# A change to a kernel

A Trainium2 kernel in raw Bass. Each change is traced through the code before it is run; then its result is given, and at the end why.

## The inputs

From the reference program:

~~~python
kernel_name = 'mk_xattn_seq_d4_seqx_r4_85a322'
~~~

The reference program's inputs, by name, type and shape:

~~~text
x: float32 [8, 112, 320]
ctx_2048: float32 [8, 375, 512]
fside_Bx4x4_0: float32 [8, 4, 4]
fside_S_0: float32 [112]
L0_xattn_to_q_w: float32 [320, 320]
L0_xattn_to_k_w: float32 [512, 320]
L0_xattn_to_v_w: float32 [512, 320]
L0_xattn_to_k_object_w: float32 [512, 320]
L0_xattn_to_v_object_w: float32 [512, 320]
L0_xattn_to_k_others_w: float32 [512, 320]
L0_xattn_to_v_others_w: float32 [512, 320]
L0_xattn_to_k_ip_w: float32 [512, 320]
L0_xattn_to_v_ip_w: float32 [512, 320]
L0_xattn_to_out_w: float32 [320, 320]
L0_xattn_to_out_b: float32 [320]
L1_xattn_w_q: float32 [320, 320]
L1_xattn_w_k: float32 [512, 320]
L1_xattn_w_v: float32 [512, 320]
L1_xattn_w_k_ip: float32 [512, 320]
L1_xattn_w_v_ip: float32 [512, 320]
L1_xattn_w_out: float32 [320, 320]
L1_xattn_b_out: float32 [320]
L2_xattn_Wq: float32 [320, 320]
L2_xattn_Wk: float32 [320, 512]
L2_xattn_Wv: float32 [320, 512]
L2_xattn_Wk_ip: float32 [320, 512]
L2_xattn_Wv_ip: float32 [320, 512]
L2_xattn_Wo: float32 [320, 320]
L2_xattn_bo: float32 [320]
L3_xattn_W_q: float32 [320, 320]
L3_xattn_W_k: float32 [512, 320]
L3_xattn_W_v: float32 [512, 320]
L3_xattn_W_k_ip: float32 [512, 320]
L3_xattn_W_v_ip: float32 [512, 320]
L3_xattn_W_out: float32 [320, 320]
L3_xattn_b_out: float32 [320]
~~~

## The kernel

This version passes the check below. Parts that the changes do not touch are left out, as marked.

~~~python
from contextlib import ExitStack
import concourse.bass as bass
from concourse import mybir
F32 = mybir.dt.float32
BF16 = mybir.dt.bfloat16
ACT = mybir.ActivationFunctionType
ALU = mybir.AluOpType
AX = mybir.AxisListType
B, SQ, C, T, CC = 8, 112, 320, 375, 512
H, D = 20, 16
SCALE = D ** -0.5
NEG = -10000.0
EPS = 1e-12
SEM_SCALE = 0.5
TXT = 77
MAIN = [367, 367, 375, 371]
SEGS = [[(0, TXT), (TXT, 367)], [(0, 367)], [(0, TXT), (TXT, 375)], [(0, 371)]]
SMALL = [[0, 1], [2, 3], [], [4]]
QUAD = [0, 1, 2, 3, 3]
NCK = CC // 128
# ... lines 21 to 26 stand in the diff
CHUNKS = GROUPS * NT
VW = 22
BURSTS = [(0, 1), (2, 3), (4,)]
ONE_COL, R_COL, N_COL = 16, 17, 21
KPARTS = [0, 0, 0, 1, 1, 2]
QPARTS = [0, 1, 2, 0, 1, 0]
QORDER = sorted(QPARTS)
PAIRS = 4 * B // 2
TWOS = H // 2
WIDE = 2 * SQ
PROWS = 16 * len(KPARTS)
XROWS = PROWS + 4
# ... lines 39 to 47 stand in the diff
GRAM_W = 371 + 243 + 115
def layer(u):
    return u // B
def batch(u):
    return u % B
def second_half(l):
    return 2 * HALF - MAIN[l]
def rows_of(l, c):
    return min(128, MAIN[l] - 128 * c)
def small_groups(u):
# ... lines 58 to 65 stand in the diff
    return [g in groups for groups in BURSTS].index(True)
def o_uses(u):
    return min(u, L3) * len(BURSTS) + max(0, u - L3) * (GROUPS + 1)
def small_dmas(u):
    return sum(small_groups(v) for v in range(u + 1))
def parts_of(u, p):
    kind, i = PIECES[layer(u)][p]
    return 3 if kind == "K" and i < 2 and len(SEGS[layer(u)]) == 2 else 2
def passes(n, count, columns=128):
    return count * 2 * max(n / 1200, columns / 1200 + 0.005)
def kv_us(u, p, part):
    l = layer(u)
    kind, i = PIECES[l][p]
    t0, t1 = SEGS[l][-1]
    if kind == "K" and i == 2:
        return passes(HALF, 2) + 0.1
    if kind == "K":
        return passes(TXT, NCK) if part == 2 else passes(t1 - t0, 2)
    return passes(T - 128 * i if kind == "G" else C, 2)
def fractions(s):
    steps = []
    if s + 1 < UNITS:
        fill = [(p, part) for p in range(len(PIECES[layer(s + 1)])) for part in range(parts_of(s + 1, p))]
        steps += [(k / len(fill), "kv", s + 1, n) for k, n in enumerate(fill)]
        if s % 2:
            steps += [(0.40 if s < 0 else 0.36, "Q", (s + 1) // 2, 0), (0.42 if s < 0 else 0.41, "Q", (s + 1) // 2, 1)]
    for i, (_, slot) in enumerate(SETUPS):
        if s == slot:
            steps += [(0.66 if i else 0.39, "X", i, 0), (0.76 if i else 0.395, "Xt", i, 0)]
            if i == 0:
# ... lines 96 to 101 stand in the diff
    if 1 <= s <= UNITS:
        u = s - 1
        first, span = 0.14, 0.76
        steps += [(first + span * k / CHUNKS, "b", u, k) for k in range(CHUNKS)]
        for g in range(GROUPS):
            last = first + span * (3 * g + 2) / CHUNKS
            if layer(u) == 3 or g == BURSTS[burst_of(g)][-1]:
                steps.append((last + 0.055, "pv", u, g))
            if layer(u) == 3:
                steps += [(last + 0.056 + 0.03 * i, "g", u, NT * g + i) for i in range(NT)]
        if layer(u) == 3:
            steps.append((0.99, "n", u, GROUPS - 1))
        elif small_groups(u):
            steps.append((0.55, "t", u, 0))
        steps.append((0.995, "H", u, 0))
# ... lines 117 to 124 left out
class Plan:
    ROOM = {"kv": 2, "misc": 1}
    def __init__(self):
        self.steps, self.next, self.chain = {}, {}, {}
        self.takes, self.leaves, self.begin, self.moves = {}, {}, {}, {}
    def add(self, engine, kind, u, n, us, place, after, chain=None, lag=0.15, moves=None):
        key = (engine, kind, u, n)
        chain = (engine, chain or kind)
        after = [a for a in after if a is not None]
# ... lines 134 to 136 left out
        self.steps[key] = (engine, us, lag, place, after)
# ... lines 138 to 140 left out
    def run(self):
        waits = {}
        for key, (_, _, _, _, after) in self.steps.items():
# ... lines 144 to 152 left out
        held, order, mode = {}, {e: [] for e in free}, None
        for key, (engine, _, _, place, _) in self.steps.items():
            if not waits[key]:
                ready[engine].append(key)
        def start(key):
            begin = max(free[key[0]], at[key])
            if key in self.takes:
                begin = max(begin, min(rooms[self.takes[key]]))
            return begin
        while any(ready.values()):
# ... lines 163 to 167 left out
            _, us, lag, _, _ = self.steps[key]
# ... lines 169 to 179 left out
            if key in self.moves:
                queue[e] = max(queue[e], end) + self.moves[key]
                lag = queue[e] + 1.8 - end
            order[e].append((end,) + key[1:])
            if key in self.leaves:
                name, which = held[self.leaves[key]]
                rooms[name][which] = end + lag
            for follower in self.next.get(key, []):
                waits[follower] -= 1
                at[follower] = max(at[follower], end + (lag if follower[0] != key[0] else 0.0))
                if not waits[follower]:
                    ready[follower[0]].append(follower)
        assert sum(len(keys) for keys in order.values()) == len(self.steps), "steps that never begin"
# ... lines 193 to 199 stand in the diff
    place, slots = {}, {}
    now = 0.0
    for s in range(-1, UNITS + 2):
        slots[s] = now
        length = 70.0 if s > L3 else 42.0
        for fraction, kind, u, n in fractions(s):
            place[kind, u, n] = now + fraction * length
        now += length
    def pe(kind, u, n, us, after, lag=0.25):
        return add("PE", kind, u, n, us, place[kind, u, n], after,
                   "late" if kind in ("T", "R") else "values" if kind in ("n", "g") else None, lag)
    def follow(engine, kind, u, n, us, after, chain=None, lag=0.12, then=0.0, moves=None):
        base = max([place.get(a[1:], 0.0) if a[0] == "PE" or a not in plan.steps else plan.steps[a][3]
                    for a in after if a] + [0.0])
        return add(engine, kind, u, n, us, base + then, after, chain, lag, moves)
    def past(engine, kind, u, n=0):
        return (engine, kind, u, n) if (engine, kind, u, n) in plan.steps else None
# ... lines 217 to 219 left out
    def unit_front(u):
        l = layer(u)
        if u < 2:
            context = None
        else:
            p = len(PIECES[layer(u - 2)]) - 1
            context = add("ACT", "L", u, 0, 0.5, slots[u - 2], [("PE", "kv", u - 2, (p, parts_of(u - 2, p) - 1))],
                          moves=3.2)
        if u == 0:
            add("ACT", "Sv", 0, 0, 1.3, 18.0, [("ACT", "q", 0, 5)], moves=4.5)
        weights = past("SP", "W", l) if batch(u) == 0 else None
        packs = []
        for p, (kind, i) in enumerate(PIECES[l]):
            if kind == "K":
                clear = [past("SP", "k", u - 1, (packs_at(u - 1, i), len(KPARTS) - 1)), past("POOL", "k", u - 1, piece_at(u - 1, i))]
            else:
                clear = [past("PE", "pv", u - 3, GROUPS - 1), past("DVE", "o3", u - 3, GROUPS - 1)]
# ... lines 237 to 243 stand in the diff
                    first = last
            plan.takes[first] = "kv"
            wide = HALF if i == 2 else MAIN[l]
            if kind == "K":
                one = follow("ACT", "c", u, p, 0.17 + wide / 1200, [last, past("SP", "k", u - 1, (packs_at(u - 1, i), len(KPARTS) - 1))])
                rest = follow("DVE", "k", u, p, 0.2 + wide / 1050, [one, past("POOL", "k", u - 1, piece_at(u - 1, i))])
                two = follow("ACT", "k", u, p, 0.22 + wide / 1200, [rest])
                three = follow("POOL", "k", u, p, 0.15 + wide / 520 + 0.2 * small_groups(u),
                               [two, past("DVE", "Xt", [0, 1, 1, 2][l]) if batch(u) == 0 and SMALL[l] else None])
                if i:
                    for r in range(len(KPARTS)):
                        packed = follow("SP", "k", u, (p, r), 0.63 * i,
                                        [three, past("PE", "b", u - 3, CHUNKS - 1)], moves=1.1 if i == 1 else 0.6)
                    packs.append(packed)
                plan.leaves[rest] = first
            elif kind == "G":
# ... lines 260 to 267 stand in the diff
                                                        past("SP", "WQ", l), past("SP", "q", u - 1, len(QPARTS) - 1)])
            plan.takes[q] = "misc"
            if u == 0:
                plan.begin[q] = LANDED["q"]
            elif u == 2:
                plan.steps[q][4].append(("ACT", "x", 0, 0))
            one = follow("ACT", "q1", pair, part, [0.5, 0.41][part], [q, past("SP", "q", u - 1, len(QPARTS) - 1)])
            rest = follow("DVE", "q1", pair, part, [0.55, 0.42][part], [one, past("DVE", "q2", pair - 1, part)])
            plan.leaves[rest] = q
            two = follow("ACT", "q2", pair, part, [0.52, 0.42][part], [rest])
            follow("DVE", "q2", pair, part, [0.55, 0.42][part], [two])
        free = past("PE", "b", u - 3, CHUNKS - 1)
        for r, part in enumerate(QORDER):
            made = [("ACT", "q1", pair, 1), ("ACT", "q2", pair, 1), ("DVE", "q2", pair, 1)][part]
            keys = past("SP", "k", u - 1, (piece_at(u - 1, 2), len(KPARTS) - 1)) if u % 2 else None
# ... lines 283 to 293 left out
        plan.takes[m] = "misc"
        one = follow("ACT", "M", u, 0, 0.3, [m, past("ACT", "M2", u - 1)])
        two = follow("DVE", "M", u, 0, 0.3, [one])
        plan.leaves[two] = m
# ... lines 298 to 316 left out
    def unit_back(u):
# ... lines 318 to 326 left out
            ready = follow("POOL", "w", u, 0, 0.9 * small_groups(u), [loaded, past_small("PE", "T", u)], then=6.0)
        values = [("ACT", "v", u, p) for p, (kind, _) in enumerate(PIECES[l]) if kind == "V"][-1]
        for k in range(CHUNKS):
            g, c = k // NT, k % NT
            b = pe("b", u, k, 0.21, [("ACT", "M2", u, 0), ring("b", u * CHUNKS + k - 2),
                                     past("DVE", "H", u - 1) if k == 0 else None,
                                     ("ACT", "X", 0, 1) if u == 0 and k == 0 else None])
            gn = u * GROUPS + g - 3
            freed = None
            if c == 0 and gn >= 0:
                freed = ("PE", "pv", gn // GROUPS, BURSTS[burst_of(gn % GROUPS)][-1]) if gn < L3 * GROUPS else \
                    ("DVE", "z", gn // GROUPS, NT * (gn % GROUPS) + 2)
            e = follow("ACT", "e", u, k, 0.58, [b, freed])
            burst = [g] if l == 3 else BURSTS[burst_of(g)]
            if c < NT - 1 or g < burst[-1]:
                continue
# ... lines 343 to 349 stand in the diff
                    y = pe("g", u, NT * g + i, 0.76 * (i + 1),
                           [pv, past("DVE", "o" if g > 1 else "o3", u if g > 1 else u - 1, g - 1 if g > 1 else GROUPS - 1)])
                    plan.takes[y] = "kv"
                    product = follow("DVE", "z", u, NT * g + i, 0.68,
                                     [y, past("DVE", "o" if g > 1 else "o3", u if g > 1 else u - 1, g - 1 if g > 1 else GROUPS - 1)])
                    plan.leaves[product] = y
                    if i:
                        total = follow("POOL", "z", u, NT * g + i, 1.2, [product])
        last = ("DVE", "o", u, GROUPS - 1)
        if l == 3:
            n = pe("n", u, GROUPS - 1, 0.2, [total, last])
            last = follow("DVE", "o3", u, GROUPS - 1, 0.5, [n], "o")
        heads = pe("H", u, 0, 0.56 * len(SEGS[l]), [last, e])
        final = follow("DVE", "H", u, 0, [3.4, 1.6, 3.4, 2.6][l], [heads, past("PE", "T", u - 1)])
# ... lines 364 to 369 left out
        if small_groups(u):
            t = pe("t", u, 0, 0.25, [("DVE", "h3" if l == 3 else "e", u, 0), past("PE", "T", u - 2)])
            plan.takes[t] = "misc"
            copied = follow("ACT", "t", u, 0, 0.38, [t, past("PE", "T", u - 2)])
            plan.leaves[copied] = t
            added = [copied, ready]
        turned = pe("T", u, 0, 0.68 * (1 + small_groups(u)), [final] + added)
        plan.takes[turned] = "misc"
        pair = u // 2
        copied = follow("ACT", "T", u, 0, 0.48, [turned, past("PE", "R", pair - 1, 1)])
        plan.leaves[copied] = turned
        for part in range(2 if u % 2 else 0):
# ... lines 382 to 387 left out
    def setup(i):
# ... lines 389 to 393 left out
        copied = follow("ACT", "X", i, 0, 0.5, [x, past("SP", "small", i - 1)])
# ... lines 395 to 398 left out
        else:
            x = pe("X", 0, 1, 2.4, [("ACT", "Sv", 0, 0), keys])
            copied = follow("ACT", "X", 0, 1, 0.5, [x])
# ... lines 402 to 409 left out
    for u in range(UNITS):
# ... lines 411 to 416 left out
        if u == 7:
            norms = pe("N", 0, 0, 0.25, [("DVE", "mask", 0, 0), ("PE", "Q", 3, 1)])
# ... lines 419 to 428 left out
        if batch(u) == 3 and u >= 2 * B:
            l = layer(u)
            add("SP", "WO", l, 0, 1.0, slots[u - B] + 22.0, [("PE", "R", ((l - 1) * B - 1) // 2, 1)], "load", 12.0)
# ... lines 432 to 435 left out
    return plan.run()
ORDER, PLACES = make_plan()
TENSOR, SCALAR, VECTOR, POOL, SYNC = [ORDER[e] for e in ("PE", "ACT", "DVE", "POOL", "SP")]
def banks():
    bank, before, held = {}, {}, {}
    for _, kind, u, n in TENSOR:
        if kind == "g" or kind == "kv" and n[1] == 0:
            use = (kind, u, n if kind == "g" else n[0])
            which = PLACES["PE", kind, u, n][1]
            bank[use], before[use], held[which] = which, held.get(which), use
# ... lines 446 to 452 stand in the diff
    with ExitStack() as ctx:
        def sb(name, shape, dt=F32):
            return ctx.enter_context(nc.sbuf_tensor(name, shape, dt))
        def sem(name):
            return ctx.enter_context(nc.semaphore(name))
        WA = {n: sb("wa_" + n, [128, NCK, C]) for n in ("k", "v", "kip", "vip")}
        WB = {n: sb("wb_" + n, [128, NCK, C]) for n in ("k", "v")}
        W = [WA, WB, WA, WB]
        WQ2 = sb("wq", [128, 2, NT, C])
        WO2 = sb("wo", [128, 2, NT, C])
# ... lines 463 to 468 left out
        KP_ALL = sb("k_packed", [128, 3 * H * T], BF16)
        KP = [KP_ALL[:, k * H * T:(k + 1) * H * T].rearrange("p (h t) -> p h t", h=H) for k in range(3)]
        KP32 = KP_ALL[:, 2 * H * T:3 * H * T].bitcast(F32)
        SPARE = [KP32[:, i * NCK * C:(i + 1) * NCK * C].rearrange("p (k c) -> p k c", k=NCK) for i in range(2)]
# ... lines 473 to 477 left out
        VT = [sb(f"v_text{k}", [128, H, VW]) for k in range(3)]
        KC01 = sb("k_parts01", [128, 3, 2, T], BF16)
        KC = [KC01[:, :, 0, :], KC01[:, :, 1, :], sb("k_parts2", [128, 3, HALF + 8], BF16)]
        KR = [sb(f"k_rest{t}", [128, HALF if t == 2 else T]) for t in range(NT)]
        QC = sb("q_parts", [128, 3, 5, SQ], BF16)
# ... lines 483 to 488 stand in the diff
        OTS = sb("o_heads", [128, GROUPS, 2, SQ])
        MX = sb("neg_max", [SQ, 2 * H])
        MP = sb("max_parts", [2 * H, 2, SQ], BF16)
        SM = sb("small_scores", [SQ, 2, H, 4])
        SM3 = [sb(f"small_scores3{p}", [SQ, 1, H, 4]) for p in range(3)]
# ... lines 494 to 500 left out
        QS = sb("sem", [SQ, H, 4])
# ... lines 502 to 505 left out
        OS = sb("o_sum", [SQ, C])
# ... lines 507 to 526 left out
        SEG = sb("segments", [4, T], BF16)
# ... lines 528 to 530 left out
        ST = [bank("scores_t0"), bank("scores_t1")]
        KVB = [bank("kv0"), bank("kv1")]
        OT = bank("o_acc")
        MI = bank("misc")
        w_in = [sem(f"w_in{l}") for l in range(LAYERS)]
        w0_in = {n: sem("w0_in_" + n) for n in WA}
        wq_in = [sem(f"wq_in{l}") for l in range(LAYERS)]
# ... lines 538 to 543 stand in the diff
        zeroed, pads_zeroed, v_pads, seg_ready = sem("zeroed"), sem("pads_zeroed"), sem("v_pads"), sem("seg_ready")
        xs_ready, xs_copied, xt_ready = sem("xs_ready"), sem("xs_copied"), sem("xt_ready")
        ks_rest, ks_ready, vs_stored = sem("ks_rest"), sem("ks_ready"), sem("vs_stored")
        ip_sq, ip_ready, ip_summed, ip_sqrt = sem("ip_sq"), sem("ip_ready"), sem("ip_summed"), sem("ip_sqrt")
        kv_ready = sem("kv_ready")
        k1_ready, k_rest, k2_ready, k3_ready = sem("k1_ready"), sem("k_rest"), sem("k2_ready"), sem("k3_ready")
        v_ready, ones_ready, g_ready = sem("v_ready"), sem("ones_ready"), sem("g_ready")
        q_ready, q1_ready, q_rest = sem("q_ready"), sem("q1_ready"), sem("q_rest")
        q2_ready, q3_ready = sem("q2_ready"), sem("q3_ready")
        k_packed = [sem("k_packed01"), sem("k_packed2")]
        q_packed = [[sem(f"q_packed01_{e}"), sem(f"q_packed2_{e}")] for e in range(2)]
        s_ready, s_used = sem("s_ready"), sem("s_used")
        m_ready, m1_ready, m2_ready, m_packed = sem("m_ready"), sem("m1_ready"), sem("m2_ready"), sem("m_packed")
        st_ready, exp_done, pv_done, ot_used = sem("st_ready"), sem("exp_done"), sem("pv_done"), sem("ot_used")
        gp_ready, z_ready = sem("gp_ready"), sem("z_ready")
        z_pair, z_summed, n_added, o_done = sem("z_pair"), sem("z_summed"), sem("n_added"), sem("o_done")
        sx_ready, se_ready, ps_ready = sem("sx_ready"), sem("se_ready"), sem("ps_ready")
        pst_ready, pst_copied, vr_in, vb_ready = sem("pst_ready"), sem("pst_copied"), sem("vr_in"), sem("vb_ready")
        sq_ready, sq_done = sem("sq_ready"), sem("sq_done")
        o2_ready, h_used, o_ready = sem("o2_ready"), sem("h_used"), sem("o_ready")
        otf_ready, otf_copied, y_ready, x_ready = sem("otf_ready"), sem("otf_copied"), sem("y_ready"), sem("x_ready")
        stored = sem("stored")
        dve_step = sem("dve_step")
# ... lines 567 to 579 left out
        def _(sp):
            def load_w(name, dst, s):
                sp.dma_start(dst[:, :, :], ins[name].rearrange("(k p) c -> p k c", p=128)).then_inc(s, 16)
            def load_third(name, dst, s):
                sp.dma_start(dst[:, 0:2, :], ins[name][0:256, :].rearrange("(k p) c -> p k c", p=128)).then_inc(s, 16)
                sp.dma_start(dst[64:128, 2, :], ins[name][256:C, :]).then_inc(s, 16)
            def load_q(l):
                load_third(f"L{l}_q", WQ[l], wq_in[l])
                sp.dma_start(WQ[l][0:64, 2, :], ins[f"L{l}_q"][256:C, :]).then_inc(wq_in[l], 16)
            load_w("L0_kip", WA["kip"], w0_in["kip"])
            sp.dma_start(SEG32, ins["segments"]).then_inc(segments_in, 16)
            load_w("L0_k", WA["k"], w0_in["k"])
            load_q(0)
            sp.dma_start(CS[:, :, :, :],
                         ins["ctx_small"].rearrange("(k p) g n -> p k g n", p=128)).then_inc(tokens_in, 16)
            for n in ("S0_k", "S1_k"):
# ... lines 596 to 601 stand in the diff
                sp.dma_start(HM[:, :], ins["head_mask"]).then_inc(const_in, 16)
                sp.dma_start(GXY[:, :], ins["grid"]).then_inc(const_in, 16)
                sp.dma_start(SPM[:, :], ins["spatial"]).then_inc(const_in, 16)
                sp.dma_start(BB[:, :, :, :], ins["boxes"].rearrange("(o b) m c -> o b m c", o=1)
                             .to_broadcast([SQ, B, 4, 4])).then_inc(const_in, 16)
            def pack_rows(k, s):
                sp.dma_start(KP[k][PROWS:XROWS, :, :],
                             SEG[:, :].rearrange("p (o t) -> p o t", o=1).to_broadcast([4, H, T])).then_inc(s, 16)
            def store_small(i):
                groups = SETUPS[i][0]
                n = 32 * len(groups)
                sp.wait_ge(xs_copied, i + 2)
                sp.dma_start(dram_vs.rearrange("g b n c -> (g b n) c")[32 * groups[0]:32 * groups[0] + n, :],
                             XS[n:2 * n, :]).then_inc(vs_stored, 16)
            def pack_k(u, i, r):
                rows, part = KP[u % 3][D * r:D * r + D, :, :], KPARTS[r]
                if r == 0:
                    if u > 2:
                        sp.wait_ge(st_ready, CHUNKS * (u - 2))
                    elif u == 2:
                        sp.wait_ge(xs_ready, 2)
                    sp.wait_ge(k3_ready, 3 * u + i + 1)
                if i == 1:
                    sp.dma_start(rows[:, 0:16, :], KC01[:, part, :, :]).then_inc(k_packed[0], 16)
                else:
                    b0 = second_half(layer(u))
# ... lines 628 to 635 stand in the diff
                elif kind == "rows":
                    sp.wait_ge(seg_ready, 1)
                    if u == 0:
                        pack_rows(0, rows_in)
                        pack_rows(1, rows_in)
                    else:
                        sp.wait_ge(xs_ready, 2)
# ... lines 643 to 645 left out
                elif kind == "WS":
                    sp.wait_ge(xs_ready, u + 1)
# ... lines 648 to 651 left out
                elif kind == "W":
                    if u == 1:
                        sp.wait_ge(xs_ready, 4)
                    else:
                        sp.wait_ge(kv_ready, piece_base(B * (u - 1)))
                    for name in W[u]:
                        load_w(f"L{u}_{name}", W[u][name], w_in[u])
                elif kind == "WQ":
                    if u > 1:
                        sp.wait_ge(q_ready, B * (u - 1))
                    load_q(u)
                elif kind == "WO":
                    if u > 1:
                        sp.wait_ge(y_ready, B * (u - 1))
                    if u == 0:
                        sp.wait_ge(pads_zeroed, 2)
                    load_third(f"L{u}_o", WO[u], wo_in[u])
            sp.wait_ge(stored, 32 * B)
        @block.tensor
        def _(pe):
            mm = nc.tensor.matmul
# ... lines 673 to 698 left out
            def token_norms():
                pe.wait_ge(ip_sq, 1)
                misc_free(("N", 0, 0))
                mm(MI[0:SQ, 0:NCK * 32], ONES[:, :], SQI[:, :, :].rearrange("p k n -> p (k n)"),
                   start=True, stop=True).then_inc(ip_ready, 1)
            def kv_bank_free(use):
# ... lines 705 to 708 left out
                    pe.wait_ge(z_ready, CHUNKS * (u - L3) + n + 1)
                    return
                what, i = PIECES[layer(u)][n]
                if what == "K":
                    pe.wait_ge(k_rest, 3 * u + i + 1)
# ... lines 714 to 721 stand in the diff
                kind, u, n = MISC_BEFORE[use]
                if kind == "Q":
                    pe.wait_ge(q_rest, 2 * u + n + 1)
                elif kind == "M":
                    pe.wait_ge(m2_ready, u + 1)
                elif kind == "t":
                    pe.wait_ge(pst_copied, small_nth(u))
                elif kind == "T":
                    pe.wait_ge(otf_copied, u + 1)
                elif kind == "R":
                    pe.wait_ge(x_ready, 2 * u + n + 1)
                elif kind == "X":
# ... lines 734 to 739 stand in the diff
                dst = KVB[BANK["kv", u, p]]
                if part == 0:
# ... lines 742 to 748 stand in the diff
                chunks = range(2 * part, 2 * part + 2)
                two = len(SEGS[l]) == 2
                if kind == "K" and i == 2:
                    t0 = SEGS[l][-1][0]
                    keys = {"first": (W[l]["kip" if two else "k"], t0, HALF, 0, t0),
                            "second": (W[l]["kip" if two else "k"], HALF, MAIN[l], 64, second_half(l)),
                            "text": (W[l]["k"], 0, t0, 0, 0)}
                    order = ["first", "second"] * 2 + ["first"] * 2 + ["second"] + ["text"] * 2 + ["second"] \
                        + ["text"] * 2 if two else ["first", "second"] * NCK
                    for at in range(len(order) // 2 * part, len(order) // 2 * (part + 1)):
                        which, k = order[at], order[:at].count(order[at])
                        w, lo, hi, p0, d0 = keys[which]
                        last = mm(dst[p0:p0 + 64, d0:d0 + hi - lo], w[:, k, 256:C], ct[:, k, lo:hi],
                                  start=(k == 0), stop=(k == NCK - 1), tile_position=(0, p0))
                elif kind == "K":
                    c0 = COLS[i][0]
                    t0, t1 = SEGS[l][-1]
                    if part < 2:
                        w = W[l]["kip" if two else "k"]
                        for k in chunks:
                            last = mm(dst[:, t0:t1], w[:, k, c0:c0 + 128], ct[:, k, t0:t1],
                                      start=(k == 0), stop=(k == NCK - 1))
                    else:
                        if u == 0:
                            pe.wait_ge(w0_in["k"], 16)
# ... lines 774 to 783 stand in the diff
                    for k in chunks:
                        last = mm(dst[0:r, 0:C], ct[:, k, 128 * i:128 * i + r], w[:, k, :],
                                  start=(k == 0), stop=(k == NCK - 1))
                else:
                    r = rows_of(3, i)
                    for k in chunks:
                        last = mm(dst[0:r, 0:T - 128 * i], ct[:, k, 128 * i:128 * i + r], ct[:, k, 128 * i:T],
                                  start=(k == 0), stop=(k == NCK - 1))
                if part == parts_of(u, p) - 1:
                    last.then_inc(kv_ready, 1)
            def project(pair, part, w, x):
                c0 = COLS[part][0]
                for k in range(NT):
                    last = mm(MI[:, 0:WIDE], w[:, k, c0:c0 + 128], x(k, None), start=(k == 0), stop=(k == NT - 1))
# ... lines 798 to 804 left out
            def queries(pair, part):
# ... lines 806 to 813 left out
                else:
                    pe.wait_ge(x_ready, 2 * (pair - B // 2) + 2)
# ... lines 816 to 835 left out
            def maxima(u):
                pe.wait_ge(s_used, (u + 1) * TWOS)
                misc_free(("M", u, 0))
                nc.tensor.transpose(MI[0:2 * H, 0:SQ], MX[:, :], IDN[0:SQ, 0:SQ]).then_inc(m_ready, 1)
# ... lines 840 to 846 left out
            def back_scores(u, k):
# ... lines 848 to 861 left out
                for j in range(4):
                    h = 4 * g + j
                    last = mm(ST[n % 2][0:r, j * SQ:(j + 1) * SQ],
                              KP[u % 3][0:XROWS, h, 128 * c:128 * c + r], QP[u % 3][0:XROWS, h, :],
                              start=True, stop=True)
                last.then_inc(st_ready, 1)
            def back_values(u, g):
                l = layer(u)
# ... lines 870 to 877 stand in the diff
                    pe.wait_ge(ot_used, o_uses(u) + (g if l == 3 else burst_of(g)))
                else:
                    pe.wait_ge(zeroed, 1)
                    pe.wait_ge(v_pads, 1)
                for nth, grp in enumerate(burst):
                    gn = u * GROUPS + grp
                    lo = 2 * SQ * nth
                    o0 = lo + (SQ if ns == 2 or l == 3 else 0)
                    pt = PT[gn % 3]
                    for c in range(NT):
                        pe.wait_ge(exp_done, gn * NT + c + 1)
                        r = rows_of(l, c)
                        if c == 0 and ns == 2:
# ... lines 891 to 893 left out
                        for j in range(4):
                            last = mm(OT[32 * j:32 * j + VW, o0:o0 + SQ], VA[u % 3][0:r, c, 4 * grp + j, :],
                                      pt[0:r, c, j * SQ:(j + 1) * SQ], start=(c == 0), stop=(c == 2),
                                      tile_position=(0, 32 * j))
                if l == 3 and g:
                    norm(u, g - 1)
                else:
                    last.then_inc(o_done if l == 3 else pv_done, 1)
            def gram(u, k):
                g, i = k // NT, k % NT
                gn = u * GROUPS + g
                dst = KVB[BANK["g", u, k]]
# ... lines 906 to 922 left out
            def final_heads(u):
# ... lines 924 to 928 left out
                for s in range(len(SEGS[l])):
                    for g in range(GROUPS):
                        dst = ST[1][0:SQ, s * 128:s * 128 + 128] if g == 4 else \
# ... lines 932 to 958 left out
            for _, kind, u, n in TENSOR:
# ... lines 960 to 973 left out
                elif kind == "M":
# ... lines 975 to 979 left out
                elif kind == "T":
                    final_transpose(u)
                elif kind == "R":
                    final_project(u, n)
                elif kind == "X":
                    small_setup(u, n)
                elif kind == "Xt":
# ... lines 987 to 992 stand in the diff
                return nc.scalar.activation(dst, src, ACT.Copy, scale=scale)
            def load_ctx(u):
                if u > 1:
                    act.wait_ge(kv_ready, piece_base(u - 1))
                act.dma_start(CT[u % 2][:, :, :], ins["ctx0" if layer(u) == 0 else "ctx1"][batch(u)]
                              .rearrange("(k p) t -> p k t", p=128)).then_inc(ctx_in[u % 2], 16)
            def load_x(b0, b1, s):
                for k in range(2):
                    act.dma_start(XT[:, k, b0:b1, :], ins["x_t"][b0:b1, 128 * k:128 * k + 128, :]
                                  .rearrange("b p q -> p b q")).then_inc(s, 16)
                for e in range(2):
                    act.dma_start(XT[64 * e:64 * e + 64, 2, b0 + e:b1:2, :], ins["x_t"][b0 + e:b1:2, 256:C, :]
                                  .rearrange("b p q -> p b q")).then_inc(s, 16)
            def load_v(name, dst, s):
                act.dma_start(dst[:, :, :], ins[name].rearrange("(k p) c -> p k c", p=128)).then_inc(s, 16)
# ... lines 1008 to 1012 left out
            def setup_copy(i, n):
# ... lines 1014 to 1019 left out
                copy(XS[lo:hi, :], (MI if i else ST[0])[lo:hi, 0:C]).then_inc(xs_copied, 1)
# ... lines 1021 to 1024 left out
            def k_first(u, p):
# ... lines 1026 to 1030 left out
                copy(KC[i][:, 0, 0:m], KVB[BANK["kv", u, p]][:, 0:m]).then_inc(k1_ready, 1)
            def k_second(u, p):
                i = PIECES[layer(u)][p][1]
                m = HALF if i == 2 else MAIN[layer(u)]
                act.wait_ge(k_rest, 3 * u + i + 1)
                copy(KC[i][:, 1, 0:m], KR[i][:, 0:m]).then_inc(k2_ready, 1)
            def v_copy(u, p):
                l = layer(u)
                kind, i = PIECES[l][p]
                act.wait_ge(kv_ready, piece_base(u) + p + 1)
                if u - 3 >= L3:
                    act.wait_ge(n_added, GROUPS * (u - 2 - L3))
                elif u > 2:
                    act.wait_ge(pv_done, len(BURSTS) * (u - 2))
# ... lines 1045 to 1054 stand in the diff
            def query_first(pair, part):
                act.wait_ge(q_ready, 2 * pair + part + 1)
                if pair:
                    for e in range(2):
                        act.wait_ge(q_packed[e][0], 96 * pair)
                        act.wait_ge(q_packed[e][1], 96 * pair)
                n = 2 if part else 3
                copy(QC[:, 0, part:5 - part:2, :], MI[:, 0:n * SQ].rearrange("p (t q) -> p t q", t=n)).then_inc(q1_ready, 1)
            def query_second(pair, part):
                act.wait_ge(q_rest, 2 * pair + part + 1)
                copy(QC[:, 1, part:5 - part:2, :], QR[:, part:5 - part:2, :]).then_inc(q2_ready, 1)
            def exponentials(u, k):
# ... lines 1067 to 1069 left out
                before = gn - 3
                if c == 0 and before >= L3 * GROUPS:
                    act.wait_ge(z_ready, NT * (before + 1 - L3 * GROUPS))
                elif c == 0 and before >= 0:
                    act.wait_ge(pv_done, len(BURSTS) * (before // GROUPS) + burst_of(before % GROUPS) + 1)
# ... lines 1075 to 1077 left out
            def maxima(u):
# ... lines 1079 to 1081 left out
                copy(MP[:, 0, :], MI[0:2 * H, 0:SQ]).then_inc(m1_ready, 1)
# ... lines 1083 to 1100 left out
            def load_small_v(u):
# ... lines 1102 to 1107 left out
                for k, g in enumerate(SMALL[layer(u)]):
                    act.dma_start(VR[:, k, :], dram_vs[g, batch(u)].rearrange("(o n) c -> o n c", o=1)
                                  .to_broadcast([H, 4, C])).then_inc(vr_in, 16)
            def store(pair, part):
                b = batch(2 * pair)
# ... lines 1113 to 1115 left out
                if part == 0:
                    for e in range(2):
                        act.dma_start(out_t[b + e, 256:C, :], XT[64 * e:64 * e + 64, 2, b + e, :]).then_inc(stored, 16)
            for _, kind, u, n in SCALAR:
                if kind == "c":
# ... lines 1121 to 1128 stand in the diff
                    query_second(u, n)
                elif kind == "q":
                    pack_q(act, u, n)
                elif kind == "e":
                    exponentials(u, n)
                elif kind == "M":
# ... lines 1135 to 1146 left out
                elif kind == "T":
# ... lines 1148 to 1150 left out
                    copy(OTF[:, :, u % 2, :], MI[:, 0:NT * SQ].rearrange("p (t q) -> p t q", t=NT)).then_inc(otf_copied, 1)
# ... lines 1152 to 1167 left out
        def _(dve):
            v = nc.vector
            steps = [0]
            def step(instruction):
                steps[0] += 1
                instruction.then_inc(dve_step, 1)
                dve.wait_ge(dve_step, steps[0])
# ... lines 1175 to 1198 left out
            def small_keys(i):
# ... lines 1200 to 1202 left out
                src = (MI if i else ST[0])[:, C:C + NT * 64].rearrange("p (t g n) -> p t g n", t=NT, g=2)[:, :, 0:n, :]
# ... lines 1204 to 1207 left out
                v.tensor_tensor(rest, src, parts[0], ALU.subtract).then_inc(ks_rest, 1)
# ... lines 1209 to 1211 left out
            def token_norms():
                flat_ipi = IPI[:, :, :].rearrange("p b n -> p (b n)")
                dve.wait_ge(ip_ready, 1)
                v.tensor_reduce(flat_ipi, MI[0:SQ, 0:NCK * 32].rearrange("p (k n) -> p n k", k=NCK),
                                AX.X, ALU.add).then_inc(ip_summed, 1)
# ... lines 1217 to 1229 left out
            def gram(u, p):
                i = PIECES[3][p][1]
                r, wd = rows_of(3, i), MAIN[3] - 128 * i
                src = KVB[BANK["kv", u, p]]
# ... lines 1234 to 1236 left out
                elif u > 2:
                    dve.wait_ge(pv_done, len(BURSTS) * (u - 2))
# ... lines 1239 to 1242 left out
                v.tensor_copy(GM[u % 3][i][0:r, 0:min(r, 128)], src[0:r, 0:min(r, 128)]).then_inc(g_ready, 1)
# ... lines 1244 to 1254 left out
            def max_of(u, n):
# ... lines 1256 to 1263 left out
                if small_groups(u):
                    m = small_groups(u)
                    dst = SM3[u % 3][:, :, h:h + 2, :] if l == 3 else SM[:, 0:m, h:h + 2, :]
# ... lines 1267 to 1275 left out
            def maxima(u):
                dve.wait_ge(m1_ready, u + 1)
                v.tensor_tensor(MP[:, 1, :], MI[0:2 * H, 0:SQ], MP[:, 0, :], ALU.subtract).then_inc(m2_ready, 1)
# ... lines 1279 to 1329 left out
            def copy_out(u, g):
                ns = len(SEGS[layer(u)])
                if g == (0 if layer(u) == 3 else BURSTS[0][-1]) and u:
                    dve.wait_ge(o2_ready, u)
                if layer(u) < 3:
                    groups = BURSTS[burst_of(g)]
                    dve.wait_ge(pv_done, u * len(BURSTS) + burst_of(g) + 1)
                    v.tensor_copy(OTS[:, groups[0]:g + 1, 0:ns, :], OT[:, 0:4 * SQ].rearrange(
                        "p (g s q) -> p g s q", g=2, s=2)[:, 0:len(groups), 0:ns, :]).then_inc(ot_used, 1)
# ... lines 1339 to 1356 left out
            def final(u):
                l = layer(u)
                ns = len(SEGS[l])
# ... lines 1360 to 1375 left out
                for s in range(ns):
                    dst = [OS, O2][s]
# ... lines 1378 to 1399 left out
            def result(pair, part):
# ... lines 1401 to 1406 left out
                for e in range(0 if part else 2):
                    p0 = 64 * e
# ... lines 1409 to 1454 left out
        def _(pool):
            g_ = nc.gpsimd
            g_.memset(XT[64:128, 2, 0:B:2, :], 0.0).then_inc(pads_zeroed, 1)
# ... lines 1458 to 1479 left out
            def ones(u):
                if u - 3 >= L3:
                    pool.wait_ge(n_added, GROUPS * (u - 2 - L3))
                elif u > 2:
                    pool.wait_ge(pv_done, len(BURSTS) * (u - 2))
# ... lines 1485 to 1519 left out
def kernel(**inputs):
# ... lines 1521 to 1566 left out
    text = (np.arange(T) < TXT).astype(f)
# ... lines 1568 to 1570 left out
    arrays, ins = {}, {}
    for name, a in data.items():
        a = np.ascontiguousarray(a)
        arrays["in_" + name] = a
        ins[name] = nc.dram_tensor("in_" + name, a.shape, mybir.dt.from_np(a.dtype), kind="ExternalInput").ap()
# ... lines 1576 to 1579 left out
~~~

## The check

Each version is built for the chip and then run in the instruction-level simulator with its race detector on. The run must end, and the outputs must be finite and agree with the reference within bounds. A version can fail by a data race, a semaphore race, a deadlock, NaN or inf, wrong values, a read of memory that it has not written, or a refusal by the build. The simulator fills memory that was never written with NaN and refuses most reads of bytes that still belong to an earlier tile.

## Change 1, to the kernel above

~~~diff
--- before.py
+++ after.py
@@ -21,6 +21,7 @@
 NT = 3
 COLS = [(0, 0), (128, 0), (192, 64)]
 HALF = 188
+LEFT = TXT - 64
 LAYERS = 4
 UNITS = LAYERS * B
 GROUPS = 5
@@ -39,9 +40,9 @@
 L3 = 3 * B
 SETUPS = [([0, 1], -1), ([2, 3], 2), ([4], 4)]
 PIECES = [
-    [("K", 0), ("K", 1), ("K", 2), ("VT", 0), ("V", 0), ("V", 1), ("V", 2)],
     [("K", 0), ("K", 1), ("K", 2), ("V", 0), ("V", 1), ("V", 2)],
-    [("K", 0), ("K", 1), ("K", 2), ("VT", 0), ("V", 0), ("V", 1), ("V", 2)],
+    [("K", 0), ("K", 1), ("K", 2), ("V", 0), ("V", 1), ("V", 2)],
+    [("K", 0), ("K", 1), ("K", 2), ("V", 0), ("V", 1), ("V", 2)],
     [("K", 0), ("K", 1), ("K", 2), ("V", 0), ("V", 1), ("V", 2), ("G", 0), ("G", 1), ("G", 2)],
 ]
 GRAM = [0, 371, 371 + 243]
@@ -58,8 +59,10 @@
     return len(SMALL[layer(u)])
 def piece_base(u):
     return sum(len(PIECES[layer(v)]) for v in range(u))
-def v_base(u):
-    return sum(1 for v in range(u) for kind, _ in PIECES[layer(v)] if kind in ("V", "VT"))
+def two_segments(u):
+    return len(SEGS[layer(u)]) == 2
+def left_nth(u):
+    return sum(1 for v in range(u + 1) if two_segments(v) and v % 3 == u % 3)
 def small_nth(u):
     return sum(1 for v in range(u + 1) if small_groups(v))
 def burst_of(g):
@@ -96,6 +99,8 @@
                 steps.append((0.90, "X", i, 1))
     if s == 6:
         steps.append((0.70, "N", 0, 0))
+    if s in (0, 2 * B - 1):
+        steps.append((0.05 if s == 0 else 0.70, "VL", s and 2, 0))
     if 0 <= s < UNITS:
         steps += [(0.10 + 0.80 * n / TWOS, "s", s, n) for n in range(TWOS)]
         steps.append((0.91, "M", s, 0))
@@ -193,7 +198,7 @@
         return order, held
 ISSUED = {"SP": 14.0, "ACT": 7.0}
 LOADED = {"SP": 17.0, "ACT": 21.0}
-LANDED = {"kip": 7.5, "k": 10.0, "q": 12.0, "v": 19.0, "vip": 21.0, "context": 17.0, "small_k": 17.0, "x": 6.0}
+LANDED = {"kip": 7.5, "k": 10.0, "q": 12.0, "v": 19.0, "vip": 21.0, "left": 27.0, "context": 17.0, "small_k": 17.0, "x": 6.0}
 def make_plan():
     plan = Plan()
     add = plan.add
@@ -237,7 +242,7 @@
             for part in range(parts_of(u, p)):
                 last = pe("kv", u, (p, part), kv_us(u, p, part), [context, weights] + clear)
                 if u == 0:
-                    plan.begin[last] = LANDED[{"VT": "v", "V": "vip"}.get(kind, "k" if part == 2 or i == 2 else "kip")]
+                    plan.begin[last] = LANDED["vip" if kind == "V" else "k" if part == 2 or i == 2 else "kip"]
                 elif u == 1:
                     plan.begin[last] = LANDED["context"]
                 if part == 0:
@@ -260,8 +265,18 @@
                 done_ = follow("DVE", "G", u, p, 0.9, [last, past("PE", "pv", u - 3, GROUPS - 1), past("DVE", "o3", u - 3, GROUPS - 1)])
                 plan.leaves[done_] = first
             else:
-                copied = follow("ACT", "v" if kind == "V" else "vt", u, p, 0.5, [last, past("PE", "pv", u - 3, GROUPS - 1)], "v")
+                both = i == 0 and two_segments(u)
+                copied = follow("ACT", "v", u, p, 1.0 if both else 0.5, [last, past("PE", "pv", u - 3, GROUPS - 1)], "v")
                 plan.leaves[copied] = first
+        if two_segments(u):
+            if batch(u) == 0:
+                text = pe("VL", l, 0, passes(C, NCK), [weights])
+                if u == 0:
+                    plan.begin[text] = LANDED["left"]
+                plan.takes[text] = "misc"
+                copied = follow("ACT", "VL", l, 0, 0.5, [text])
+                plan.leaves[copied] = text
+            follow("SP", "vl", u, 0, 0.63, [("ACT", "VL", l, 0), past("PE", "pv", u - 3, GROUPS - 1)], then=4.0, moves=0.4)
         pair = u // 2
         for part in range(2 if u % 2 == 0 else 0):
             q = pe("Q", pair, part, [2.0, 1.14][part], [past("DVE", "R", pair - B // 2, part), past("DVE", "R", pair - B // 2, 1),
@@ -343,7 +358,7 @@
             before = past("DVE", "o", u, burst[0] - 1) if burst[0] else past("DVE", "o3" if layer(max(u - 1, 0)) == 3 else "o", u - 1, GROUPS - 1)
             norms = past("POOL", "z", u, NT * g - 1) if l == 3 else None
             pv = pe("pv", u, g, len(burst) * (0.57 + 0.19 * (len(SEGS[l]) - 1)) + 0.19 * (l == 3 and g > 0),
-                    [e, values, ("POOL", "one", u, 0), before, norms, ("DVE", "G", u, len(PIECES[3]) - 1) if l == 3 else None])
+                    [e, values, ("POOL", "one", u, 0), before, norms, ("SP", "vl", u, 0) if two_segments(u) else None, ("DVE", "G", u, len(PIECES[3]) - 1) if l == 3 else None])
             follow("DVE", "o", u, g, 0.45 + 0.12 * len(SEGS[l]) * (len(burst) - 1), [pv, past("PE", "H", u - 1)], "o")
             if l == 3:
                 for i in range(NT):
@@ -446,7 +461,7 @@
     return bank, before
 BANK, BEFORE = banks()
 MISC_USES = [(kind, u, n) for _, kind, u, n in TENSOR
-             if kind in ("Q", "M", "t", "T", "R", "N") or kind == "X" and u]
+             if kind in ("Q", "M", "t", "T", "R", "N", "VL") or kind == "X" and u]
 MISC_BEFORE = {use: MISC_USES[i - 1] if i else None for i, use in enumerate(MISC_USES)}
 def build(nc, ins, out_t):
     dram_vs = nc.dram_tensor("small_v", (5, B, 4, C), F32, kind="Internal").ap()
@@ -483,6 +498,8 @@
         QR = sb("q_rest", [128, 5, SQ])
         PT = [sb(f"probs{k}", [128, NT, 4 * SQ]) for k in range(3)]
         ZT = [sb(f"gp{k}", [128, NT, 4 * SQ]) for k in range(2)]
+        CL = ZT[0][:, :, :].rearrange("p k q -> p (k q)")[:, 0:NCK * B * LEFT].rearrange("p (k b n) -> p k b n", k=NCK, b=B)
+        TL = ZT[1][0:B * LEFT, 0, 0:C]
         GM_ALL = sb("gram", [128, 2304])
         GM = [[GM_ALL[:, k * GRAM_W + GRAM[j]:k * GRAM_W + GRAM[j] + MAIN[3] - 128 * j] for j in range(NT)]
               for k in range(3)]
@@ -538,6 +555,8 @@
         wo_in = [sem(f"wo_in{l}") for l in range(LAYERS)]
         tokens_in, const_in, marks_in, segments_in = sem("tokens_in"), sem("const_in"), sem("marks_in"), sem("segments_in")
         ident_in, small_v0_in = sem("ident_in"), sem("small_v0_in")
+        left_in, vl_ready, vl_copied = sem("left_in"), sem("vl_ready"), sem("vl_copied")
+        vl_in = [sem(f"vl_in{k}") for k in range(3)]
         small_in, rows_in, rows2_in = [sem(f"small_in{i}") for i in range(3)], sem("rows_in"), sem("rows2_in")
         x_first, x_rest = sem("x_first"), sem("x_rest")
         ctx_in = [sem(f"ctx_in{p}") for p in range(2)]
@@ -596,6 +615,9 @@
                 load_w(n, WS[n], small_in[0])
             sp.dma_start(IDN[:, :], ins["ident"]).then_inc(ident_in, 16)
             sp.dma_start(IPM[:, :], ins["image_rows"]).then_inc(marks_in, 16)
+            for k in range(NCK):
+                sp.dma_start(CL[:, k, :, :], ins["ctx0"][:, 128 * k:128 * k + 128, TXT - LEFT:TXT]
+                             .rearrange("b p t -> p b t")).then_inc(left_in, 16)
             def load_const():
                 sp.dma_start(BIAS[:, :, :], ins["biases"]).then_inc(const_in, 16)
                 sp.dma_start(BIAS3[64:128, :, :], ins["biases"][0:64, :, :]).then_inc(const_in, 16)
@@ -628,8 +650,17 @@
                     sp.dma_start(rows[:, 16:H, 0:HALF], KC[2][0:64, part, 0:HALF]).then_inc(k_packed[1], 16)
                     sp.dma_start(rows[:, 16:H, HALF:T],
                                  KC[2][64:128, part, b0:b0 + T - HALF]).then_inc(k_packed[1], 16)
+            def place_left(u):
+                sp.wait_ge(vl_copied, layer(u) // 2 + 1)
+                if u > 2:
+                    sp.wait_ge(pv_done, len(BURSTS) * (u - 2))
+                b = batch(u)
+                sp.dma_start(VT[u % 3][TXT - LEFT:TXT, :, 0:D],
+                             TL[LEFT * b:LEFT * b + LEFT, :].rearrange("p (h c) -> p h c", h=H)).then_inc(vl_in[u % 3], 16)
             for _, kind, u, n in SYNC:
-                if kind == "k":
+                if kind == "vl":
+                    place_left(u)
+                elif kind == "k":
                     pack_k(u, PIECES[layer(u)][n[0]][1], n[1])
                 elif kind == "q":
                     pack_q(sp, u, n)
@@ -714,8 +745,7 @@
                 elif what == "G":
                     pe.wait_ge(g_ready, 3 * (u - L3) + i + 1)
                 else:
-                    order = [piece for piece in PIECES[layer(u)] if piece[0] in ("V", "VT")]
-                    pe.wait_ge(v_ready, v_base(u) + order.index((what, i)) + 1)
+                    pe.wait_ge(v_ready, NT * u + i + 1)
             def misc_free(use):
                 if MISC_BEFORE[use] is None:
                     return
@@ -734,6 +764,19 @@
                     pe.wait_ge(ks_rest, u + 1)
                 elif kind == "N":
                     pe.wait_ge(ip_summed, 1)
+                elif kind == "VL":
+                    pe.wait_ge(vl_copied, u // 2 + 1)
+            def text_left(l):
+                if l == 0:
+                    pe.wait_ge(left_in, 16 * NCK)
+                    pe.wait_ge(w0_in["v"], 16)
+                else:
+                    pe.wait_ge(w_in[l], 16 * len(W[l]))
+                misc_free(("VL", l, 0))
+                for k in range(NCK):
+                    last = mm(MI[0:B * LEFT, 0:C], CL[:, k, :, :].rearrange("p b n -> p (b n)"), W[l]["v"][:, k, :],
+                              start=(k == 0), stop=(k == NCK - 1))
+                last.then_inc(vl_ready, 1)
             def kv_piece(u, p, part):
                 l, ct = layer(u), CT[u % 2]
                 kind, i = PIECES[l][p]
@@ -742,7 +785,8 @@
                     if p == 0:
                         pe.wait_ge(ctx_in[u % 2], 16 * (u // 2 + 1))
                     if u == 0:
-                        pe.wait_ge(w0_in[{"K": "kip", "VT": "v", "V": "vip"}[kind]], 16)
+                        for name in {"K": ["kip"], "V": ["v", "vip"]}[kind]:
+                            pe.wait_ge(w0_in[name], 16)
                     elif batch(u) == 0 and p == 0:
                         pe.wait_ge(w_in[l], 16 * len(W[l]))
                     kv_bank_free(("kv", u, p))
@@ -774,10 +818,11 @@
                         for k in range(NCK):
                             last = mm(dst[:, 0:TXT], W[l]["k"][:, k, c0:c0 + 128], ct[:, k, 0:TXT],
                                       start=(k == 0), stop=(k == NCK - 1))
-                elif kind == "VT":
+                elif kind == "V" and two and i == 0:
                     for k in chunks:
-                        last = mm(dst[0:TXT, 0:C], ct[:, k, 0:TXT], W[l]["v"][:, k, :],
-                                  start=(k == 0), stop=(k == NCK - 1))
+                        for p0, name in ((0, "v"), (64, "vip")):
+                            last = mm(dst[p0:p0 + 64, 0:C], ct[:, k, p0:p0 + 64], W[l][name][:, k, :],
+                                      start=(k == 0), stop=(k == NCK - 1), tile_position=(0, p0))
                 elif kind == "V":
                     w = W[l]["vip" if two else "v"]
                     r = rows_of(l, i)
@@ -870,8 +915,10 @@
                 ns = len(SEGS[l])
                 burst = [g] if l == 3 else BURSTS[burst_of(g)]
                 if burst[0] == 0:
-                    pe.wait_ge(v_ready, v_base(u + 1))
+                    pe.wait_ge(v_ready, NT * (u + 1))
                     pe.wait_ge(ones_ready, u + 1)
+                    if ns == 2:
+                        pe.wait_ge(vl_in[u % 3], 16 * left_nth(u))
                     if l == 3:
                         pe.wait_ge(g_ready, 3 * (u - L3 + 1))
                 if u or g > burst[-1] - burst[0]:
@@ -987,6 +1034,8 @@
                     small_setup_t(u)
                 elif kind == "N":
                     token_norms()
+                elif kind == "VL":
+                    text_left(u)
         @block.scalar
         def _(act):
             def copy(dst, src, scale=1.0):
@@ -1045,10 +1094,8 @@
                 elif u == 0:
                     act.wait_ge(marks_in, 16)
                 src = KVB[BANK["kv", u, p]]
-                if kind == "VT":
-                    copy(VT[u % 3][0:TXT, :, 0:D],
-                         src[0:TXT, 0:C].rearrange("p (h c) -> p h c", h=H)).then_inc(v_ready, 1)
-                    return
+                if i == 0 and two_segments(u):
+                    copy(VT[u % 3][0:64, :, 0:D], src[0:64, 0:C].rearrange("p (h c) -> p h c", h=H))
                 r = rows_of(l, i)
                 copy(VA[u % 3][0:r, i, :, 0:D], src[0:r, 0:C].rearrange("p (h c) -> p h c", h=H),
                      scale=IPM[0:r, 1:2] if i == 0 and len(SEGS[l]) == 2 else 1.0).then_inc(v_ready, 1)
@@ -1121,8 +1168,14 @@
                     k_first(u, n)
                 elif kind == "k":
                     k_second(u, n)
-                elif kind in ("v", "vt"):
+                elif kind == "v":
                     v_copy(u, n)
+                elif kind == "VL":
+                    act.wait_ge(vl_ready, u // 2 + 1)
+                    if u:
+                        for k in range(3):
+                            act.wait_ge(vl_in[k], 16 * left_nth(B - 3 + (k - B) % 3))
+                    copy(TL, MI[0:B * LEFT, 0:C]).then_inc(vl_copied, 1)
                 elif kind == "q1":
                     query_first(u, n)
                 elif kind == "q2":
~~~

### Trace

1. Hunks in order.
 - LEFT = 13.
 - PIECES of layers 0 and 2 lose ("VT", 0), leaving 6 pieces.
 - v_base is replaced by two_segments and left_nth.
 - fractions places "VL" 0 in slot 0 and "VL" 2 in slot 15.
 - LANDED gains "left".
 - The plan adds PE VL, ACT VL and SP vl, and pv depends on SP vl.
 - MISC_USES gains VL.
 - CL aliases ZT[0] and TL aliases ZT[1].
 - New semaphores are left_in, vl_ready, vl_copied and vl_in[3].
 - SP loads CL and gains place_left.
 - PE: kv_bank_free counts NT*u+i+1, text_left writes MI, and V piece 0 is split into two column tiles.
 - back_values has new waits.
 - ACT: v_copy makes two copies for piece 0, and a VL branch is added.

2. Shapes. CL takes 4*8*13 = 416 of the 3*448 = 1344 floats per partition in ZT[0]. TL is 104 partitions by 320 floats inside row 0 (448) of ZT[1]. In text_left the stationary operand is [128, 104], the moving one [128, 320], and the output MI[0:104, 0:320] fits one bank. Row 13*b+n of the output matches the (b n) order of CL, and place_left reads rows 13b to 13b+13. For b = 7 that is 91 to 104, in bounds.

3. CL load. Four DMAs write CL[:, k, :, :] from ctx0 tokens 64 to 77, each adding 16 to left_in. The wait is 16*NCK = 64, the full total, so no partial count passes. Layer 2 reads the same CL at VL 2 with no reload. CL is first overwritten by the z products of layer 3, unit 24, which follow later PE work.

4. Does layer 2 get the right text? load_ctx uses "ctx1" for layers 1 to 3, while CL comes from "ctx0". The values are right only if tokens 64 to 76 agree in both. The lines that build the two arrays are left out. Both layers name the same text segment (0, 77) with only the image part differing in length, and nothing printed shows different text. This remains an open risk.

5. V piece 0. For each k, tile p0 = 0 gives tokens 0 to 63 with "v" on partitions 0 to 63, and p0 = 64 gives tokens 64 to 127 with "vip" on partitions 64 to 127. start is set at k = 0 for each. By the Trainium skill's PSUM page, the zero region is the bank times the quadrants written, so quadrants 0-1 and 2-3 do not clear each other. Both tiles share the row tile, so this is a column tiling, which that skill permits within one bank. All 128 partitions are written before the copies read.

6. Does VA stay right? The second copy scales rows by IPM[0:r, 1:2], which already masked the text rows of the old vip result. Rows 0 to 63 now hold text values rather than vip values, finite either way, and multiply by the same mask. Rows 64 to 76 are still vip values under the mask. VT gets rows 0 to 63 by the ACT copy and 64 to 76 by DMA, together the 77 rows of TXT. In layers 0 and 2, columns from 16 on belong to the Pool writes, untouched here.

7. The first copy of v_copy carries no increment. The increment is on the second copy, on the same engine. The Trainium skill's PSUM page calls ScalarE's queue strict FIFO, and the VA copy behind it signals completion, so v_ready covers the VT copy and its read of the KV bank.

8. v_ready counts. Every unit now has exactly V 0, 1, 2. Piece (u, i) makes the count 3u+i+1. Unit 0: 1, 2, 3. Unit 8, piece 0: 25. Unit 31, piece 2: 96. back_values waits 3(u+1). kv_ready uses piece_base over the shortened lists on every side printed.

9. vl_in counts. Unit 0 waits vl_in[0] >= 16, unit 3 waits 32, unit 6 waits 48. Unit 16 uses slot 1 after units 1, 4, 7, so left_nth = 4 and it waits 64. Could unit u+3's DMA fill the wait of unit u? It first waits pv_done >= 3*(u+1), which PE reaches only after its own wait in unit u. The semaphore holds one DMA at a time. The same pv_done wait covers reuse of the VT slot.

10. TL rewrite for layer 2. ACT waits vl_in[k] >= 16*left_nth(5 + (k-8)%3). k = 0 gives unit 6, count 3; k = 1 gives unit 7, count 3; k = 2 gives unit 5, count 2. These are the last layer 0 DMAs of each slot, and since each DMA follows its slot's predecessor, all eight reads of TL are done. Units 16 on wait vl_copied >= 2, so their increments cannot meet this wait. The last read, unit 23, is awaited by PE before its pv, and unit 24's z products come after that PE work.

11. MI turns. misc_free(("VL", l, 0)) waits for the previous user. The next user waits vl_copied >= u//2+1, 1 for VL 0 and 2 for VL 2. ACT waits vl_ready at the same numbers. Each increment is attached to the last matmul or the copy.

12. Weights. VL 0 reads WA["v"] after w0_in["v"] >= 16. The layer 2 load waits kv_ready >= piece_base(8), raised by PE after unit 7's pieces; VL 0 is placed in slot 0, long before. VL 2 waits w_in[2] >= 64. V piece 0 of unit 0 waits for both "v" and "vip".

13. Can the queues lock? SP vl waits for ACT VL and pv of u-3, both in the plan, as are the pv wait on vl, the weights and the misc room. ACT VL 2's waits on units 5 to 7 are absent from the plan. However, vl 7 needs only ACT VL 0 and pv of unit 4, and VL 2 needs W 2, which follows unit 7's V pieces and so the same pv, so no cycle forms. `s and 2` gives 0 and 2, matching the keys VL 0 and VL 2.

14. Any hidden users of ZT, such as a startup memset, would stand in lines left out; printed lines show none before layer 3.

15. Weighing: all counts, tiles and orders close. The riskiest new access is ACT's second write of TL over layer 0's DMA sources, closed by `act.wait_ge(vl_in[k], 16 * left_nth(B - 3 + (k - B) % 3))`. The remaining doubts are ctx0 text serving layer 2 and unseen ZT uses. The forecast is a pass.

Verdict before the run: it passes the check (chance of passing: 80 in 100).

### Result

The version passed the check. It also gave the right result on a Trainium2 chip.

## Why change 1 passed

A near version failed with a semaphore race:

~~~text
SemaphoreRace: PE (I-1737) waits for semaphore $125 vl_in >= 16, which can be met by SP (I-123) (incremented it to 16) and also by SP (I-127) (incremented it to 48): on hardware the wait may pass after either.
~~~

From that version to this one:

~~~diff
--- before.py
+++ after.py
@@ -63,5 +63,5 @@
     return len(SEGS[layer(u)]) == 2
 def left_nth(u):
-    return sum(1 for v in range(u + 1) if two_segments(v))
+    return sum(1 for v in range(u + 1) if two_segments(v) and v % 3 == u % 3)
 def small_nth(u):
     return sum(1 for v in range(u + 1) if small_groups(v))
@@ -556,5 +556,6 @@
         tokens_in, const_in, marks_in, segments_in = sem("tokens_in"), sem("const_in"), sem("marks_in"), sem("segments_in")
         ident_in, small_v0_in = sem("ident_in"), sem("small_v0_in")
-        left_in, vl_ready, vl_copied, vl_in = sem("left_in"), sem("vl_ready"), sem("vl_copied"), sem("vl_in")
+        left_in, vl_ready, vl_copied = sem("left_in"), sem("vl_ready"), sem("vl_copied")
+        vl_in = [sem(f"vl_in{k}") for k in range(3)]
         small_in, rows_in, rows2_in = [sem(f"small_in{i}") for i in range(3)], sem("rows_in"), sem("rows2_in")
         x_first, x_rest = sem("x_first"), sem("x_rest")
@@ -656,5 +657,5 @@
                 b = batch(u)
                 sp.dma_start(VT[u % 3][TXT - LEFT:TXT, :, 0:D],
-                             TL[LEFT * b:LEFT * b + LEFT, :].rearrange("p (h c) -> p h c", h=H)).then_inc(vl_in, 16)
+                             TL[LEFT * b:LEFT * b + LEFT, :].rearrange("p (h c) -> p h c", h=H)).then_inc(vl_in[u % 3], 16)
             for _, kind, u, n in SYNC:
                 if kind == "vl":
@@ -918,5 +919,5 @@
                     pe.wait_ge(ones_ready, u + 1)
                     if ns == 2:
-                        pe.wait_ge(vl_in, 16 * left_nth(u))
+                        pe.wait_ge(vl_in[u % 3], 16 * left_nth(u))
                     if l == 3:
                         pe.wait_ge(g_ready, 3 * (u - L3 + 1))
@@ -1173,5 +1174,6 @@
                     act.wait_ge(vl_ready, u // 2 + 1)
                     if u:
-                        act.wait_ge(vl_in, 16 * B)
+                        for k in range(3):
+                            act.wait_ge(vl_in[k], 16 * left_nth(B - 3 + (k - B) % 3))
                     copy(TL, MI[0:B * LEFT, 0:C]).then_inc(vl_copied, 1)
                 elif kind == "q1":
~~~

The easiest place to break is the count on the DMAs that place text rows 64 to 76 in VT. `place_left` waits for `pv_done` only `if u > 2`, so once `vl_copied` reaches 1 the DMAs of units 0, 1 and 2 may all be in flight.

The near version had one `vl_in` for them. Its message says PE's wait for 16 "can be met by SP (I-123)", which brought it to 16, and by SP (I-127), which brought it to 48. At 16 per DMA these are likely units 0 and 2. The DMA skill page gives the reason: engines finish independently, so a later DMA's early increments can fill an earlier count. It asks for one semaphore per in-flight slot.

Here `then_inc(vl_in[u % 3], 16)` separates the three. Within a slot, unit u+3 first waits `pv_done` for 3*(u+1), which PE signals only after its own wait of unit u. `left_nth` counts per slot: 16, 32, 48 for units 0, 3, 6, and 64 for unit 16. Before TL is rewritten, ACT waits for 48, 48 and 32 on slots 0, 1, 2, that is 3+3+2 = 8 DMAs, all of layer 0.

The trace in hindsight. The forecast was right. Step 9 decided it, with the same-slot gate on `pv_done`, and step 10 closed the rewrite of TL. It did not say that units 0, 1 and 2 are ungated against each other, which is the case the near version failed on. Step 4 left open whether "ctx0" text serves layer 2, and step 14 rested on left-out lines about other users of ZT. The correct outputs settle the first for the inputs run, and the clean race check and outputs settle the second for this schedule.

To carry over. When a change adds DMAs counted on a semaphore and waits for less than the full sum, find which of them can be in flight together, the first ungated trips included. Check that every increment a wait does not count is ordered after that wait or after the increments it counts; where one is not, give each such slot its own semaphore and let each wait count only that slot's DMAs.
